# Layer-norm statistics, adjacency mask and normalisation rescheduled across the slots of the Vector engine's step

A Trainium2 kernel in raw Bass, reviewed for correctness before it was run.

## The reference

~~~python
import numpy as np
import jax
import jax.numpy as jnp
def _softmax(x, axis=-1):
    return jax.nn.softmax(x, axis=axis)
def _gelu(x):
    return jax.nn.gelu(x, approximate=True)
def _silu(x):
    return jax.nn.silu(x)
def _sigmoid(x):
    return jax.nn.sigmoid(x)
def _layernorm(x, axis=-1, eps=1e-05):
    m = jnp.mean(x, axis=axis, keepdims=True)
    v = jnp.var(x, axis=axis, keepdims=True)
    return (x - m) / jnp.sqrt(v + eps)
def _scatter_add(tgt, idx, src, axis=0):
    return tgt.at[idx].add(src)
def _segment_sum(src, seg, n):
    return jax.ops.segment_sum(src, seg, n)
kernel_name = 'mk_adj_preln_d1_adj_r2_4a29fc'
def setup_inputs(seed: int=0):
    np.random.seed(seed)
    _w = jnp.asarray
    def _rec_inputs():
        import jax
        import jax.numpy as jnp
        _gk = jax.random.key(seed)
        x = -0.0001538 + 1 * jax.random.normal(jax.random.fold_in(_gk, 1), (64, 128, 384), jnp.float32)
        _a = jax.random.bernoulli(jax.random.fold_in(_gk, 2), 0.015625, (64, 128, 128))
        _a = jnp.logical_or(_a, jnp.eye(128, dtype=bool))
        adj = _a
        return (x, adj)
    x, adj = _rec_inputs()
    def _L0_gnn_setup():
        import jax, jax.numpy as jnp
        import numpy as np
        B, S, H = (4, 1024, 384)
        NUM_HEADS = 6
        HEAD_SIZE = H // NUM_HEADS
        NEG = -9000000000000000.0
        def _heads(x):
            b, s, _ = x.shape
            return x.reshape(b, s, NUM_HEADS, HEAD_SIZE).transpose(0, 2, 1, 3)
        key = jax.random.key(seed)
        ks = jax.random.split(key, 10)
        seq_inputs = jax.random.normal(ks[0], (B, S, H), dtype=jnp.float32)
        gm = jax.random.randint(ks[1], (B, S, S), 0, 2) > 0
        graph_mask = gm | jnp.eye(S, dtype=bool)[None]
        sc = 1.0 / np.sqrt(H)
        Wq = jax.random.normal(ks[2], (H, H), dtype=jnp.float32) * sc
        bq = jnp.zeros((H,), dtype=jnp.float32)
        Wk = jax.random.normal(ks[3], (H, H), dtype=jnp.float32) * sc
        bk = jnp.zeros((H,), dtype=jnp.float32)
        Wv = jax.random.normal(ks[4], (H, H), dtype=jnp.float32) * sc
        bv = jnp.zeros((H,), dtype=jnp.float32)
        Wf = jax.random.normal(ks[5], (H, H), dtype=jnp.float32) * sc
        bf = jnp.zeros((H,), dtype=jnp.float32)
        return {'seq_inputs': seq_inputs, 'Wq': Wq, 'bq': bq, 'Wk': Wk, 'bk': bk, 'Wv': Wv, 'bv': bv, 'Wf': Wf, 'bf': bf, 'graph_mask': graph_mask}
    _L0_gnn_all = _L0_gnn_setup()
    _L0_gnn_in = {k: v for k, v in _L0_gnn_all.items() if k in ('Wq', 'bq', 'Wk', 'bk', 'Wv', 'bv', 'Wf', 'bf')}
    del _L0_gnn_all
    return {'x': x, 'adj': adj, 'L0_gnn_Wq': _L0_gnn_in['Wq'], 'L0_gnn_bq': _L0_gnn_in['bq'], 'L0_gnn_Wk': _L0_gnn_in['Wk'], 'L0_gnn_bk': _L0_gnn_in['bk'], 'L0_gnn_Wv': _L0_gnn_in['Wv'], 'L0_gnn_bv': _L0_gnn_in['bv'], 'L0_gnn_Wf': _L0_gnn_in['Wf'], 'L0_gnn_bf': _L0_gnn_in['bf']}
def reference(x, adj, L0_gnn_Wq, L0_gnn_bq, L0_gnn_Wk, L0_gnn_bk, L0_gnn_Wv, L0_gnn_bv, L0_gnn_Wf, L0_gnn_bf):
    import jax
    import jax.numpy as jnp
    def _L0_gnn_ref(seq_inputs, Wq, bq, Wk, bk, Wv, bv, Wf, bf, graph_mask):
        import jax, jax.numpy as jnp
        import numpy as np
        B, S, H = (4, 1024, 384)
        NUM_HEADS = 6
        HEAD_SIZE = H // NUM_HEADS
        NEG = -9000000000000000.0
        def _heads(x):
            b, s, _ = x.shape
            return x.reshape(b, s, NUM_HEADS, HEAD_SIZE).transpose(0, 2, 1, 3)
        q = _heads(seq_inputs @ Wq + bq)
        k = _heads(seq_inputs @ Wk + bk)
        v = _heads(seq_inputs @ Wv + bv)
        scores = jnp.einsum('bhqd,bhkd->bhqk', q, k) / np.sqrt(HEAD_SIZE)
        bias = jnp.where(graph_mask, 0.0, NEG)[:, None]
        probs = jax.nn.softmax(scores + bias, axis=-1)
        ctx = jnp.einsum('bhqk,bhkd->bhqd', probs, v)
        ctx = ctx.transpose(0, 2, 1, 3).reshape(seq_inputs.shape[0], seq_inputs.shape[1], H)
        return ctx @ Wf + bf
    h = jnp.maximum(_layernorm(x, axis=-1), 0.0)
    x = x + _L0_gnn_ref(h, L0_gnn_Wq, L0_gnn_bq, L0_gnn_Wk, L0_gnn_bk, L0_gnn_Wv, L0_gnn_bv, L0_gnn_Wf, L0_gnn_bf, adj)
    return x
_drawn_inputs = setup_inputs
def setup_inputs(seed=0):
    import zlib
    import numpy as np
    out = dict(_drawn_inputs(seed))
    spreads = {'L0_gnn_bq': (0.0, 0.672),
     'L0_gnn_bk': (0.0, 0.8),
     'L0_gnn_bv': (0.0, 0.1),
     'L0_gnn_bf': (0.0, 0.1)}
    factors = {}
    for name, (base, spread) in spreads.items():
        noise = np.random.default_rng([zlib.crc32(name.encode()), seed]).standard_normal(out[name].shape)
        drawn = base * np.exp(spread * noise) if base else spread * noise
        out[name] = jnp.asarray(drawn.astype(out[name].dtype))
    for name, factor in factors.items():
        out[name] = (out[name] * factor).astype(out[name].dtype)
    return out
~~~

## The kernel before

This version passed the check below.

~~~python
from contextlib import ExitStack
import concourse.bass as bass
from concourse import mybir
ALU = mybir.AluOpType
ACT = mybir.ActivationFunctionType
AX = mybir.AxisListType
F32 = mybir.dt.float32
F32R = mybir.dt.float32r
F16 = mybir.dt.float16
I32 = mybir.dt.int32
U8 = mybir.dt.uint8
P = 128
GRAPHS, N, H = 64, 128, 384
HEADS, D = 6, 64
C = H // P
B = 4
GROUPS = GRAPHS // B
HALVES = 2
K = HEADS // HALVES
T = B * HALVES
QK = 2 * C
EPS = 1e-5
NEG = -9000000000000000.0
SCALE = float(D) ** -0.5
TINY = 2.0 ** -100
EXPONENT_BITS = 0x7F800000
FIRST = (-2, -1, 0)
REPS = (GROUPS - 4) // 2
LAST = (GROUPS - 3, GROUPS - 2, GROUPS - 1)
FILL = {0: [("qk", 0)], 1: [("v", 0)], 2: [("qk", 1)], 3: [("v", 1)], 4: [("qk", 2)], 5: [("v", 2)],
        6: [("qk", 3)], 7: [("qk", 4)], 8: [("qk", 5)], 9: [("v", 3)]}
FILL_LATE = {5: [("ht", 0)], 6: [("ht", 1)], 7: [("ht", 2)], 8: [("ht", 3)]}
SLOTS = T + 2
BANK_USES = [("qk", 0), ("v", 0), ("qk", 1), ("v", 1), ("f", 0), ("qk", 2), ("v", 2), ("f", 1), ("ht", 0),
             ("qk", 3), ("ht", 1), ("qk", 4), ("f", 2), ("ht", 2), ("qk", 5), ("ht", 3), ("v", 3), ("f", 3)]
BANK = {use: n % 2 for n, use in enumerate(BANK_USES)}
def nth(per_group, group, item, i):
    return per_group * group + item + 1 + 2 * per_group * i
def loads(group, i):
    return 16 * (group // 2 + 1) + 16 * i
def attends(g):
    return 0 <= g < GROUPS
def projects(g):
    return 0 <= g + 1 < GROUPS
def norms(g):
    return 0 <= g + 2 < GROUPS
def build(nc, x, adj, wq, bq, wk, bk, wv, bv, wf, bf, out):
    x_v = x.rearrange("(g b) p h -> g p b h", b=B)
    adj_v = adj.rearrange("(g b) p k -> g p b k", b=B)
    out_v = out.rearrange("(g b) p h -> g p b h", b=B)
    ctx = ExitStack()
    with ctx:
        def sb(name, shape, dt=F32):
            return ctx.enter_context(nc.sbuf_tensor(name, shape, dt))
        def pb(name):
            return ctx.enter_context(nc.psum_tensor(name, [P, 512], F32))
        def sem(name):
            return ctx.enter_context(nc.semaphore(name))
        w_raw = [sb(f"w_raw{n}", [P, C, H]) for n in range(4)]
        w_hi = [sb(f"w_hi{n}", [P, C, H], F32R) for n in range(4)]
        w_lo = [sb(f"w_lo{n}", [P, C, H], F32R) for n in range(4)]
        bias_raw = sb("bias_raw", [P, 3, C])
        bias_qk = sb("bias_qk", [P, QK])
        bv_cols = sb("bv_cols", [P, C, P])
        bf_rows = sb("bf_rows", [P, H])
        b_out = sb("b_out", [P, H])
        wv_most = sb("wv_most", [P, 1])
        wv_most_all = sb("wv_most_all", [P, 1])
        wv_bound = sb("wv_bound", [P, 1])
        v_scale = sb("v_scale", [P, 1])
        v_unscale = sb("v_unscale", [P, 1])
        ident = sb("ident", [P, P])
        minus_half = sb("minus_half", [P, B])
        eps = sb("eps", [P, B])
        x_sb = [sb(f"x_sb{n}", [P, B, H]) for n in range(2)]
        x_bf = [sb(f"x_bf{n}", [P, B, H]) for n in range(2)]
        adj_sb = [sb(f"adj_sb{n}", [P, B, N], U8) for n in range(2)]
        mask = [sb(f"mask{n}", [P, B, N]) for n in range(2)]
        ht_hi = [sb(f"ht_hi{n}", [P, C, B * N], F32R) for n in range(2)]
        ht_lo = [sb(f"ht_lo{n}", [P, C, B * N], F32R) for n in range(2)]
        qkt = [sb(f"qkt{n}", [P, QK, B * N]) for n in range(2)]
        v_hi = [sb(f"v_hi{n}", [P, B, H], F16) for n in range(2)]
        v_lo = [sb(f"v_lo{n}", [P, B, H], F16) for n in range(2)]
        stats = sb("stats", [P, B, 6])
        moments = sb("moments", [P, B, 2])
        var_eps = sb("var_eps", [P, B])
        rstd = sb("rstd", [P, B])
        h_sb = sb("h_sb", [P, B, H])
        masked = [sb(f"masked{n}", [P, K, N]) for n in range(2)]
        neg_max = [sb(f"neg_max{n}", [P, K]) for n in range(2)]
        probs = [sb(f"probs{n}", [P, K, N]) for n in range(2)]
        pt_hi = [sb(f"pt_hi{n}", [P, K * N], F16) for n in range(2)]
        pt_lo = [sb(f"pt_lo{n}", [P, K * N], F16) for n in range(2)]
        sums = [sb(f"sums{n}", [P, HEADS]) for n in range(2)]
        inv_sums = [sb(f"inv_sums{n}", [P, HEADS]) for n in range(2)]
        ctx_sb = [sb(f"ctx_sb{n}", [P, H]) for n in range(2)]
        ct_hi = [sb(f"ct_hi{n}", [P, H], F32R) for n in range(2)]
        ct_lo = [sb(f"ct_lo{n}", [P, H], F32R) for n in range(2)]
        y_sb = [sb(f"y_sb{n}", [P, H]) for n in range(2)]
        ps_proj = [pb(f"ps_proj{n}") for n in range(2)]
        ps_scores = [pb(f"ps_scores{n}") for n in range(2)]
        ps_pt = [pb(f"ps_pt{n}") for n in range(2)]
        ps_ctx = pb("ps_ctx")
        ps_ct = pb("ps_ct")
        x_loaded = [sem(f"x_loaded{n}") for n in range(2)]
        adj_loaded = [sem(f"adj_loaded{n}") for n in range(2)]
        w_loaded = [sem(f"w_loaded{n}") for n in range(4)]
        bias_loaded = sem("bias_loaded")
        bf_loaded = sem("bf_loaded")
        y_stored = [sem(f"y_stored{n}") for n in range(2)]
        consts_set = sem("consts_set")
        wv_reduced = sem("wv_reduced")
        wv_reduced_all = sem("wv_reduced_all")
        v_scale_step = sem("v_scale_step")
        w_scaled = sem("w_scaled")
        w_hi_ready = sem("w_hi_ready")
        w_split = sem("w_split")
        biases_ready = sem("biases_ready")
        bv_projected = sem("bv_projected")
        b_out_ready = sem("b_out_ready")
        stats_ready = sem("stats_ready")
        moments_ready = sem("moments_ready")
        var_eps_ready = sem("var_eps_ready")
        rstd_ready = sem("rstd_ready")
        h_ready = sem("h_ready")
        x_bf_ready = sem("x_bf_ready")
        mask_ready = sem("mask_ready")
        h_transposed = sem("h_transposed")
        ht_hi_ready = sem("ht_hi_ready")
        ht_split = sem("ht_split")
        qk_projected = sem("qk_projected")
        qk_stored = sem("qk_stored")
        v_projected = sem("v_projected")
        v_hi_ready = sem("v_hi_ready")
        v_split = sem("v_split")
        scores_ready = sem("scores_ready")
        scores_masked = sem("scores_masked")
        max_ready = sem("max_ready")
        probs_ready = sem("probs_ready")
        probs_transposed = sem("probs_transposed")
        pt_hi_ready = sem("pt_hi_ready")
        pt_split = sem("pt_split")
        values_weighted = sem("values_weighted")
        sums_inverted = sem("sums_inverted")
        ctx_normalized = sem("ctx_normalized")
        ctx_transposed = sem("ctx_transposed")
        ct_hi_ready = sem("ct_hi_ready")
        ct_split = sem("ct_split")
        y_projected = sem("y_projected")
        y_ready = sem("y_ready")
        block = ctx.enter_context(nc.Block())
        @block.sync
        def _(sp):
            def load(group, i):
                par = group % 2
                if group >= 2:
                    sp.wait_ge(h_ready, nth(B, group - 2, B - 1, i))
                    sp.wait_ge(x_bf_ready, nth(1, group - 2, 0, i))
                    sp.wait_ge(mask_ready, nth(1, group - 2, 0, i))
                at = group + 2 * i
                sp.dma_start(x_sb[par][:], x_v[at, :, :, :]).then_inc(x_loaded[par], 16)
                sp.dma_start(adj_sb[par][:], adj_v[at, :, :, :]).then_inc(adj_loaded[par], 16)
            def step(g, i):
                if g + 3 < GROUPS:
                    load(g + 3, i)
                if attends(g):
                    for b in range(B):
                        sp.wait_ge(y_ready, nth(B, g, b, i))
                        sp.dma_start(out_v[g + 2 * i, :, b, :], y_sb[b % 2][:]).then_inc(y_stored[b % 2], 16)
            load(0, 0)
            for n, w in enumerate((wq, wk, wv, wf)):
                sp.dma_start(w_raw[n][:], w.rearrange("(c p) n -> p c n", p=P)).then_inc(w_loaded[n], 16)
            for g in FIRST:
                step(g, 0)
            with sp.Fori(0, REPS) as i:
                step(1, i)
                step(2, i)
            for g in LAST:
                step(g, 0)
            for n in range(2):
                sp.wait_ge(y_stored[n], 16 * GRAPHS // 2)
        @block.gpsimd
        def _(pool):
            def inverse_deviation(group, i):
                pool.wait_ge(moments_ready, nth(1, group, 0, i))
                nc.gpsimd.tensor_tensor(var_eps[:], moments[:, :, 1], eps[:], ALU.add).then_inc(var_eps_ready, 1)
                pool.wait_ge(var_eps_ready, nth(1, group, 0, i))
                if group >= 1:
                    pool.wait_ge(h_ready, nth(B, group - 1, B - 1, i))
                nc.gpsimd.tensor_tensor(rstd[:], var_eps[:], minus_half[:], ALU.pow).then_inc(rstd_ready, 1)
            def residual(group, i):
                par = group % 2
                pool.wait_ge(x_loaded[par], loads(group, i))
                if group >= 2:
                    pool.wait_ge(y_ready, nth(B, group - 2, B - 1, i))
                nc.gpsimd.tensor_tensor(x_bf[par][:], x_sb[par][:],
                                        b_out[:].unsqueeze(1).broadcast_to([P, B, H]), ALU.add)\
                    .then_inc(x_bf_ready, 1)
            def step(g, i):
                if norms(g):
                    inverse_deviation(g + 2, i)
                if projects(g):
                    residual(g + 1, i)
            nc.gpsimd.memset(minus_half[:], -0.5).then_inc(consts_set, 1)
            nc.gpsimd.memset(eps[:], EPS).then_inc(consts_set, 1)
            nc.gpsimd.memset(ident[:], 0.0).then_inc(consts_set, 1)
            pool.wait_ge(consts_set, 3)
            nc.gpsimd.affine_select(out=ident[:], in_=ident[:], compare_op=ALU.not_equal, fill=1.0, base=0,
                                    pattern=[[-1, P]], channel_multiplier=1).then_inc(consts_set, 1)
            step(FIRST[0], 0)
            pool.wait_ge(wv_reduced, 1)
            nc.gpsimd.partition_all_reduce(wv_most_all[:], wv_most[:], P, bass.bass_isa.ReduceOp.max)\
                .then_inc(wv_reduced_all, 1)
            pool.wait_ge(b_out_ready, 1)
            for g in FIRST[1:]:
                step(g, 0)
            with pool.Fori(0, REPS) as i:
                step(1, i)
                step(2, i)
            for g in LAST:
                step(g, 0)
        @block.scalar
        def _(act):
            def exponentials(g, t, i):
                b, half = divmod(t, HALVES)
                act.wait_ge(max_ready, nth(T, g, t, i))
                if g >= 1 or t >= 2:
                    act.wait_ge(probs_transposed, nth(T, g, t - 2, i))
                if g >= 1 or b >= 2:
                    act.wait_ge(sums_inverted, nth(B, g, b - 2, i))
                for k in range(K):
                    head = HALVES * k + half
                    last = nc.scalar.activation(probs[t % 2][:, k, :], masked[t % 2][:, k, :], ACT.Exp,
                                                bias=neg_max[t % 2][:, k:k + 1],
                                                accum_out=sums[b % 2][:, head:head + 1])
                last.then_inc(probs_ready, 1)
            def probs_hi(g, t, i):
                act.wait_ge(probs_transposed, nth(T, g, t, i))
                if g >= 1 or t >= 2:
                    act.wait_ge(values_weighted, nth(T, g, t - 2, i))
                nc.scalar.activation(pt_hi[t % 2][:], ps_pt[t % 2][:, 0:K * N], ACT.Copy).then_inc(pt_hi_ready, 1)
            def ctx_hi(g, b, i):
                act.wait_ge(ctx_transposed, nth(B, g, b, i))
                if g >= 1 or b >= 2:
                    act.wait_ge(y_projected, nth(B, g, b - 2, i))
                nc.scalar.activation(ct_hi[b % 2][:], ps_ct[:, 0:H], ACT.Copy).then_inc(ct_hi_ready, 1)
            def store_qk(group, j, i):
                act.wait_ge(qk_projected, nth(QK, group, j, i))
                if group == 0 and j == 0:
                    act.wait_ge(biases_ready, 1)
                if group >= 2 and j == 0:
                    act.wait_ge(scores_ready, nth(T, group - 2, T - 1, i))
                nc.scalar.activation(qkt[group % 2][:, j, :], ps_proj[BANK["qk", j]][:], ACT.Identity,
                                     bias=bias_qk[:, j:j + 1], scale=SCALE if j < C else 1.0)\
                    .then_inc(qk_stored, 1)
            def values_hi(group, b, i):
                act.wait_ge(v_projected, nth(B, group, b, i))
                if group >= 2 and b == 0:
                    act.wait_ge(values_weighted, nth(T, group - 2, T - 1, i))
                nc.scalar.activation(v_hi[group % 2][:, b, :], ps_proj[BANK["v", b]][:, 0:H], ACT.Copy)\
                    .then_inc(v_hi_ready, 1)
            def normed_hi(group, b, i):
                act.wait_ge(h_transposed, nth(B, group, b, i))
                if group >= 2 and b == 0:
                    act.wait_ge(qk_projected, nth(QK, group - 2, QK - 1, i))
                    act.wait_ge(v_projected, nth(B, group - 2, B - 1, i))
                nc.scalar.activation(ht_hi[group % 2][:, :, b * N:(b + 1) * N],
                                     ps_proj[BANK["ht", b]][:, 0:H].rearrange("p (c n) -> p c n", c=C),
                                     ACT.Relu).then_inc(ht_hi_ready, 1)
            def fill(g, uses, i):
                for kind, j in uses:
                    if kind == "qk" and projects(g):
                        store_qk(g + 1, j, i)
                    if kind == "v" and projects(g):
                        values_hi(g + 1, j, i)
                    if kind == "ht" and norms(g):
                        normed_hi(g + 2, j, i)
            def step(g, i):
                for n in range(SLOTS):
                    if attends(g):
                        if 1 <= n <= T:
                            probs_hi(g, n - 1, i)
                        if n % 2 and n >= 3:
                            ctx_hi(g, (n - 3) // 2, i)
                        if n < T:
                            exponentials(g, n, i)
                    fill(g, FILL[n], i)
                    fill(g, FILL_LATE.get(n, []), i)
            act.dma_start(bias_raw[:, 0, :], bq.rearrange("(c p) -> p c", p=P), allow_slow_non_contiguous=True)\
                .then_inc(bias_loaded, 16)
            act.dma_start(bias_raw[:, 1, :], bk.rearrange("(c p) -> p c", p=P), allow_slow_non_contiguous=True)\
                .then_inc(bias_loaded, 16)
            act.dma_start(bias_raw[:, 2, :], bv.rearrange("(c p) -> p c", p=P), allow_slow_non_contiguous=True)\
                .then_inc(bias_loaded, 16)
            act.dma_start(bf_rows[:], bf.partition_broadcast(P)).then_inc(bf_loaded, 16)
            step(FIRST[0], 0)
            for n in range(4):
                act.wait_ge(w_loaded[n], 16)
                if n >= 2:
                    act.wait_ge(w_scaled, n - 1)
                nc.scalar.activation(w_hi[n][:], w_raw[n][:], ACT.Copy).then_inc(w_hi_ready, 1)
            for g in FIRST[1:]:
                step(g, 0)
            with act.Fori(0, REPS) as i:
                step(1, i)
                step(2, i)
            for g in LAST:
                step(g, 0)
        @block.vector
        def _(dve):
            def statistics(group, i):
                dve.wait_ge(x_loaded[group % 2], loads(group, i))
                if group >= 1:
                    dve.wait_ge(moments_ready, nth(1, group - 1, 0, i))
                for b in range(B):
                    last = nc.vector.bn_stats(stats[:, b, :], x_sb[group % 2][:, b, :])
                last.then_inc(stats_ready, 1)
            def additive_mask(group, i):
                dve.wait_ge(adj_loaded[group % 2], loads(group, i))
                if group >= 2:
                    dve.wait_ge(scores_masked, nth(T, group - 2, T - 1, i))
                nc.vector.tensor_scalar(mask[group % 2][:], adj_sb[group % 2][:], -NEG, NEG, ALU.mult, ALU.add)\
                    .then_inc(mask_ready, 1)
            def wait_to_aggregate(group, i):
                dve.wait_ge(stats_ready, nth(1, group, 0, i))
                if group >= 1:
                    dve.wait_ge(h_ready, nth(B, group - 1, B - 1, i))
                    dve.wait_ge(var_eps_ready, nth(1, group - 1, 0, i))
            def aggregate(group):
                for b in range(B):
                    last = nc.vector.bn_aggr(moments[:, b, :], stats[:, b, :])
                last.then_inc(moments_ready, 1)
            def normalize(group, b, i):
                dve.wait_ge(rstd_ready, nth(1, group, 0, i))
                if group >= 1:
                    dve.wait_ge(h_transposed, nth(B, group - 1, b, i))
                nc.vector.tensor_scalar(h_sb[:, b, :], x_sb[group % 2][:, b, :], moments[:, b, 0:1],
                                        rstd[:, b:b + 1], ALU.subtract, ALU.mult).then_inc(h_ready, 1)
            def mask_and_max(g, t, i):
                dve.wait_ge(scores_ready, nth(T, g, t, i))
                dve.wait_ge(mask_ready, nth(1, g, 0, i))
                if g >= 1 or t >= 2:
                    dve.wait_ge(probs_ready, nth(T, g, t - 2, i))
                nc.vector.tensor_tensor(masked[t % 2][:],
                                        ps_scores[t % 2][:, 0:K * N].rearrange("p (k n) -> p k n", k=K),
                                        mask[g % 2][:, t // HALVES, :].unsqueeze(1).broadcast_to([P, K, N]),
                                        ALU.add).then_inc(scores_masked, 1)
                dve.wait_ge(scores_masked, nth(T, g, t, i))
                nc.vector.tensor_reduce(neg_max[t % 2][:], masked[t % 2][:], AX.X, ALU.max, negate=True)\
                    .then_inc(max_ready, 1)
            def probs_lo(g, t, i):
                dve.wait_ge(pt_hi_ready, nth(T, g, t, i))
                nc.vector.tensor_tensor(pt_lo[t % 2][:], ps_pt[t % 2][:, 0:K * N], pt_hi[t % 2][:], ALU.subtract)\
                    .then_inc(pt_split, 1)
            def normalize_ctx(g, b, i):
                dve.wait_ge(probs_ready, nth(T, g, HALVES * b + 1, i))
                if g >= 1 or b >= 2:
                    dve.wait_ge(ctx_normalized, nth(B, g, b - 2, i))
                nc.vector.reciprocal(inv_sums[b % 2][:], sums[b % 2][:]).then_inc(sums_inverted, 1)
                dve.wait_ge(sums_inverted, nth(B, g, b, i))
                dve.wait_ge(values_weighted, nth(T, g, HALVES * b + 1, i))
                if g >= 1 or b >= 2:
                    dve.wait_ge(ctx_transposed, nth(B, g, b - 2, i))
                nc.vector.tensor_tensor(ctx_sb[b % 2][:].rearrange("p (h d) -> p h d", h=HEADS),
                                        ps_ctx[:, 0:H].rearrange("p (h d) -> p h d", h=HEADS),
                                        inv_sums[b % 2][:].unsqueeze(2).broadcast_to([P, HEADS, D]),
                                        ALU.mult).then_inc(ctx_normalized, 1)
            def ctx_lo(g, b, i):
                dve.wait_ge(ct_hi_ready, nth(B, g, b, i))
                nc.vector.tensor_tensor(ct_lo[b % 2][:], ps_ct[:, 0:H], ct_hi[b % 2][:].bitcast(F32), ALU.subtract)\
                    .then_inc(ct_split, 1)
            def finish(g, b, i):
                dve.wait_ge(y_projected, nth(B, g, b, i))
                dve.wait_ge(x_bf_ready, nth(1, g, 0, i))
                if g >= 1 or b >= 2:
                    dve.wait_ge(y_stored[b % 2], 16 * (2 * g + b // 2) + 64 * i)
                nc.vector.tensor_tensor(y_sb[b % 2][:], ps_proj[BANK["f", b]][:, 0:H], x_bf[g % 2][:, b, :],
                                        ALU.add).then_inc(y_ready, 1)
            def values_lo(group, b, i):
                dve.wait_ge(v_hi_ready, nth(B, group, b, i))
                nc.vector.tensor_tensor(v_lo[group % 2][:, b, :], ps_proj[BANK["v", b]][:, 0:H],
                                        v_hi[group % 2][:, b, :], ALU.subtract).then_inc(v_split, 1)
            def normed_lo(group, b, i):
                dve.wait_ge(ht_hi_ready, nth(B, group, b, i))
                at = slice(b * N, (b + 1) * N)
                nc.vector.scalar_tensor_tensor(out=ht_lo[group % 2][:, :, at],
                                               in0=ps_proj[BANK["ht", b]][:, 0:H].rearrange("p (c n) -> p c n", c=C),
                                               scalar=0.0, in1=ht_hi[group % 2][:, :, at].bitcast(F32),
                                               op0=ALU.max, op1=ALU.subtract).then_inc(ht_split, 1)
            def fill(g, uses, i):
                for kind, j in uses:
                    if kind == "v" and projects(g):
                        values_lo(g + 1, j, i)
                    if kind == "ht" and norms(g):
                        normed_lo(g + 2, j, i)
            def step(g, i):
                for n in range(SLOTS):
                    if attends(g) and n < T:
                        mask_and_max(g, n, i)
                    if n == 0:
                        if norms(g):
                            statistics(g + 2, i)
                            wait_to_aggregate(g + 2, i)
                        if projects(g):
                            additive_mask(g + 1, i)
                        if norms(g):
                            aggregate(g + 2)
                    if attends(g):
                        if 1 <= n <= T:
                            probs_lo(g, n - 1, i)
                        if n % 2 and n >= 3:
                            ctx_lo(g, (n - 3) // 2, i)
                    fill(g, FILL[n], i)
                    if norms(g) and 3 <= n < 3 + B:
                        normalize(g + 2, n - 3, i)
                    if attends(g):
                        if n % 2 == 0 and n >= 2:
                            normalize_ctx(g, (n - 2) // 2, i)
                        if n % 2 and n >= 3:
                            finish(g, (n - 3) // 2, i)
                    fill(g, FILL_LATE.get(n, []), i)
            def split(n):
                dve.wait_ge(w_hi_ready, n + 1)
                nc.vector.tensor_tensor(w_lo[n][:], w_raw[n][:], w_hi[n][:].bitcast(F32), ALU.subtract)\
                    .then_inc(w_split, 1)
            step(FIRST[0], 0)
            dve.wait_ge(w_loaded[2], 16)
            nc.vector.tensor_reduce(wv_most[:], w_raw[2][:], AX.XY, ALU.max, apply_absolute_value=True)\
                .then_inc(wv_reduced, 1)
            split(0)
            split(1)
            dve.wait_ge(wv_reduced_all, 1)
            nc.vector.tensor_scalar(wv_bound[:], wv_most_all[:], TINY, None, ALU.max).then_inc(v_scale_step, 1)
            dve.wait_ge(v_scale_step, 1)
            nc.vector.tensor_scalar(v_scale[:].bitcast(I32), wv_bound[:].bitcast(I32), EXPONENT_BITS, None,
                                    ALU.bitwise_and).then_inc(v_scale_step, 1)
            dve.wait_ge(v_scale_step, 2)
            nc.vector.reciprocal(v_unscale[:], v_scale[:]).then_inc(v_scale_step, 1)
            dve.wait_ge(v_scale_step, 3)
            nc.vector.tensor_scalar(w_raw[2][:], w_raw[2][:], v_unscale[:, 0:1], None, ALU.mult).then_inc(w_scaled, 1)
            dve.wait_ge(w_loaded[3], 16)
            nc.vector.tensor_scalar(w_raw[3][:], w_raw[3][:], v_scale[:, 0:1], None, ALU.mult).then_inc(w_scaled, 1)
            dve.wait_ge(bias_loaded, 48)
            nc.vector.tensor_scalar(bias_qk[:, 0:C], bias_raw[:, 0, :], SCALE, None, ALU.mult)
            nc.vector.tensor_copy(bias_qk[:, C:QK], bias_raw[:, 1, :]).then_inc(biases_ready, 1)
            nc.vector.tensor_scalar(bv_cols[:], bias_raw[:, 2, :].unsqueeze(2).broadcast_to([P, C, P]),
                                    v_unscale[:, 0:1], None, ALU.mult).then_inc(biases_ready, 1)
            split(2)
            split(3)
            dve.wait_ge(bv_projected, 1)
            dve.wait_ge(bf_loaded, 16)
            nc.vector.tensor_tensor(b_out[:], ps_ct[:, 0:H], bf_rows[:], ALU.add).then_inc(b_out_ready, 1)
            for g in FIRST[1:]:
                step(g, 0)
            with dve.Fori(0, REPS) as i:
                step(1, i)
                step(2, i)
            for g in LAST:
                step(g, 0)
        @block.tensor
        def _(pe):
            last_use = {}
            def wait_for_bank(kind, j, group, i):
                bank = BANK[kind, j]
                if bank in last_use:
                    was, item, of = last_use[bank]
                    if was == "qk":
                        pe.wait_ge(qk_stored, nth(QK, of, item, i))
                    if was == "v":
                        pe.wait_ge(v_split, nth(B, of, item, i))
                    if was == "ht":
                        pe.wait_ge(ht_split, nth(B, of, item, i))
                    if was == "f":
                        pe.wait_ge(y_ready, nth(B, of, item, i))
                last_use[bank] = kind, j, group
                return ps_proj[bank]
            def three_passes(out, a_hi, a_lo, b_hi, b_lo, first, last):
                nc.tensor.matmul(out, a_hi, b_hi, start=first, stop=False)
                nc.tensor.matmul(out, a_hi, b_lo, start=False, stop=False)
                return nc.tensor.matmul(out, a_lo, b_hi, start=False, stop=last)
            def transpose_normed(group, b, i):
                pe.wait_ge(h_ready, nth(B, group, b, i))
                ps = wait_for_bank("ht", b, group, i)
                for c in range(C):
                    last = nc.tensor.transpose(ps[:, c * N:(c + 1) * N], h_sb[:, b, c * P:(c + 1) * P], ident[:])
                last.then_inc(h_transposed, 1)
            def project_qk(group, j, i):
                w, m = divmod(j, C)
                if j == 0:
                    pe.wait_ge(ht_split, nth(B, group, B - 1, i))
                ps = wait_for_bank("qk", j, group, i)
                hi, lo = ht_hi[group % 2], ht_lo[group % 2]
                at = slice(m * P, (m + 1) * P)
                for c in range(C):
                    last = three_passes(ps[:], w_hi[w][:, c, at], w_lo[w][:, c, at], hi[:, c, :], lo[:, c, :],
                                        c == 0, c == C - 1)
                last.then_inc(qk_projected, 1)
            def project_v(group, b, i):
                ps = wait_for_bank("v", b, group, i)
                hi, lo = ht_hi[group % 2], ht_lo[group % 2]
                at = slice(b * N, (b + 1) * N)
                for c in range(C):
                    last = three_passes(ps[:, 0:H], hi[:, c, at], lo[:, c, at], w_hi[2][:, c, :], w_lo[2][:, c, :],
                                        c == 0, c == C - 1)
                last.then_inc(v_projected, 1)
            def scores(g, t, i):
                b, half = divmod(t, HALVES)
                if t == 0:
                    pe.wait_ge(qk_stored, nth(QK, g, QK - 1, i))
                if g >= 1 or t >= 2:
                    pe.wait_ge(scores_masked, nth(T, g, t - 2, i))
                rows, at = slice(half * D, (half + 1) * D), slice(b * N, (b + 1) * N)
                for k in range(K):
                    last = nc.tensor.matmul(ps_scores[t % 2][:, k * N:(k + 1) * N], qkt[g % 2][rows, k, at],
                                            qkt[g % 2][rows, C + k, at], start=True, stop=True)
                last.then_inc(scores_ready, 1)
            def transpose_probs(g, t, i):
                pe.wait_ge(probs_ready, nth(T, g, t, i))
                if g >= 1 or t >= 2:
                    pe.wait_ge(pt_split, nth(T, g, t - 2, i))
                for k in range(K):
                    last = nc.tensor.transpose(ps_pt[t % 2][:, k * N:(k + 1) * N], probs[t % 2][:, k, :], ident[:])
                last.then_inc(probs_transposed, 1)
            def weigh_values(g, t, i):
                b, half = divmod(t, HALVES)
                pe.wait_ge(pt_split, nth(T, g, t, i))
                if t == 0:
                    pe.wait_ge(v_split, nth(B, g, B - 1, i))
                if half == 0 and (g >= 1 or b >= 1):
                    pe.wait_ge(ctx_normalized, nth(B, g, b - 1, i))
                for k in range(K):
                    head = HALVES * k + half
                    at, nodes = slice(head * D, (head + 1) * D), slice(k * N, (k + 1) * N)
                    last = three_passes(ps_ctx[:, at], pt_hi[t % 2][:, nodes], pt_lo[t % 2][:, nodes],
                                        v_hi[g % 2][:, b, at], v_lo[g % 2][:, b, at], True, True)
                last.then_inc(values_weighted, 1)
            def transpose_ctx(g, b, i):
                pe.wait_ge(ctx_normalized, nth(B, g, b, i))
                if g == 0 and b == 0:
                    pe.wait_ge(b_out_ready, 1)
                else:
                    pe.wait_ge(ct_split, nth(B, g, b - 1, i))
                for c in range(C):
                    last = nc.tensor.transpose(ps_ct[:, c * P:(c + 1) * P], ctx_sb[b % 2][:, c * P:(c + 1) * P],
                                               ident[:])
                last.then_inc(ctx_transposed, 1)
            def project_out(g, b, i):
                pe.wait_ge(ct_split, nth(B, g, b, i))
                if g == 0 and b == 0:
                    pe.wait_ge(w_split, 4)
                ps = wait_for_bank("f", b, g, i)
                for c in range(C):
                    at = slice(c * P, (c + 1) * P)
                    last = three_passes(ps[:, 0:H], ct_hi[b % 2][:, at], ct_lo[b % 2][:, at],
                                        w_hi[3][:, c, :], w_lo[3][:, c, :], c == 0, c == C - 1)
                last.then_inc(y_projected, 1)
            def fill(g, uses, i):
                for kind, j in uses:
                    if kind == "qk" and projects(g):
                        project_qk(g + 1, j, i)
                    if kind == "v" and projects(g):
                        project_v(g + 1, j, i)
                    if kind == "ht" and norms(g):
                        transpose_normed(g + 2, j, i)
            def step(g, i):
                for n in range(SLOTS):
                    if attends(g) and n < T - 1:
                        scores(g, n + 1, i)
                    if projects(g) and n == SLOTS - 1:
                        scores(g + 1, 0, i)
                    if attends(g):
                        if 1 <= n <= T:
                            transpose_probs(g, n - 1, i)
                        if n % 2 and n >= 3:
                            transpose_ctx(g, (n - 3) // 2, i)
                    fill(g, FILL[n], i)
                    if attends(g):
                        if 1 <= n <= T:
                            weigh_values(g, n - 1, i)
                        if n % 2 and n >= 3:
                            project_out(g, (n - 3) // 2, i)
                    fill(g, FILL_LATE.get(n, []), i)
            pe.wait_ge(consts_set, 4)
            step(FIRST[0], 0)
            pe.wait_ge(biases_ready, 2)
            pe.wait_ge(w_scaled, 2)
            for c in range(C):
                last = nc.tensor.matmul(ps_ct[:, 0:H], bv_cols[:, c, :], w_raw[3][:, c, :],
                                        start=c == 0, stop=c == C - 1)
            last.then_inc(bv_projected, 1)
            pe.wait_ge(w_split, 3)
            for g in FIRST[1:]:
                step(g, 0)
            with pe.Fori(0, REPS) as i:
                step(1, i)
                step(2, i)
            for bank, (kind, j, group) in last_use.items():
                last_use[bank] = kind, j, group + 2 * (REPS - 1)
            for g in LAST:
                step(g, 0)
_INS = ["x", "adj", "L0_gnn_Wq", "L0_gnn_bq", "L0_gnn_Wk", "L0_gnn_bk", "L0_gnn_Wv", "L0_gnn_bv", "L0_gnn_Wf",
        "L0_gnn_bf"]
def kernel(**inputs):
    import numpy as _np
    import concourse.bacc as _bacc
    from concourse import mybir as _mybir
    from concourse.bass_utils import run_bass_kernel_spmd as _run
    nc = _bacc.Bacc("TRN2", target_bir_lowering=False, num_devices=1)
    arrays, args = {}, []
    for name in _INS:
        a = _np.ascontiguousarray(inputs[name])
        arrays[f"in_{name}"] = a
        args.append(nc.dram_tensor(f"in_{name}", a.shape, _mybir.dt.from_np(a.dtype), kind="ExternalInput").ap())
    y = nc.dram_tensor("y", (GRAPHS, N, H), _mybir.dt.float32, kind="ExternalOutput").ap()
    build(nc, *args, y)
    r = _run(nc, [arrays], core_ids=[0])
    return r.results[0]["y"]
~~~

## The change

The Vector engine used to run all four `bn_stats`, the additive mask and the aggregation for the coming groups in slot 0 of a step, holding up the attention work behind them. The change spreads the statistics over slots 0 to 2, one graph per instruction, using a `STATISTICS` table. Mask and aggregation move to slot 2, and normalisation moves to slots 4 to 7. `stats_ready` now counts one increment per graph instead of one per group, and the aggregation waits for the group's fourth.

~~~diff
--- before.py
+++ after.py
@@ -30,8 +30,11 @@
 FILL = {0: [("qk", 0)], 1: [("v", 0)], 2: [("qk", 1)], 3: [("v", 1)], 4: [("qk", 2)], 5: [("v", 2)],
         6: [("qk", 3)], 7: [("qk", 4)], 8: [("qk", 5)], 9: [("v", 3)]}
 FILL_LATE = {5: [("ht", 0)], 6: [("ht", 1)], 7: [("ht", 2)], 8: [("ht", 3)]}
 SLOTS = T + 2
+STATISTICS = {0: [0], 1: [1, 2], 2: [3]}
+AGGREGATE = 2
+NORMALIZE = (4, 5, 6, 7)
 BANK_USES = [("qk", 0), ("v", 0), ("qk", 1), ("v", 1), ("f", 0), ("qk", 2), ("v", 2), ("f", 1), ("ht", 0),
              ("qk", 3), ("ht", 1), ("qk", 4), ("f", 2), ("ht", 2), ("qk", 5), ("ht", 3), ("v", 3), ("f", 3)]
 BANK = {use: n % 2 for n, use in enumerate(BANK_USES)}
 def nth(per_group, group, item, i):
@@ -307,23 +310,22 @@
             for g in LAST:
                 step(g, 0)
         @block.vector
         def _(dve):
-            def statistics(group, i):
-                dve.wait_ge(x_loaded[group % 2], loads(group, i))
-                if group >= 1:
-                    dve.wait_ge(moments_ready, nth(1, group - 1, 0, i))
-                for b in range(B):
-                    last = nc.vector.bn_stats(stats[:, b, :], x_sb[group % 2][:, b, :])
-                last.then_inc(stats_ready, 1)
+            def statistics(group, b, i):
+                if b == 0:
+                    dve.wait_ge(x_loaded[group % 2], loads(group, i))
+                    if group >= 1:
+                        dve.wait_ge(moments_ready, nth(1, group - 1, 0, i))
+                nc.vector.bn_stats(stats[:, b, :], x_sb[group % 2][:, b, :]).then_inc(stats_ready, 1)
             def additive_mask(group, i):
                 dve.wait_ge(adj_loaded[group % 2], loads(group, i))
                 if group >= 2:
                     dve.wait_ge(scores_masked, nth(T, group - 2, T - 1, i))
                 nc.vector.tensor_scalar(mask[group % 2][:], adj_sb[group % 2][:], -NEG, NEG, ALU.mult, ALU.add)\
                     .then_inc(mask_ready, 1)
             def wait_to_aggregate(group, i):
-                dve.wait_ge(stats_ready, nth(1, group, 0, i))
+                dve.wait_ge(stats_ready, nth(B, group, B - 1, i))
                 if group >= 1:
                     dve.wait_ge(h_ready, nth(B, group - 1, B - 1, i))
                     dve.wait_ge(var_eps_ready, nth(1, group - 1, 0, i))
             def aggregate(group):
@@ -396,24 +398,25 @@
             def step(g, i):
                 for n in range(SLOTS):
                     if attends(g) and n < T:
                         mask_and_max(g, n, i)
-                    if n == 0:
-                        if norms(g):
-                            statistics(g + 2, i)
-                            wait_to_aggregate(g + 2, i)
-                        if projects(g):
-                            additive_mask(g + 1, i)
-                        if norms(g):
-                            aggregate(g + 2)
                     if attends(g):
                         if 1 <= n <= T:
                             probs_lo(g, n - 1, i)
                         if n % 2 and n >= 3:
                             ctx_lo(g, (n - 3) // 2, i)
                     fill(g, FILL[n], i)
-                    if norms(g) and 3 <= n < 3 + B:
-                        normalize(g + 2, n - 3, i)
+                    if norms(g):
+                        for b in STATISTICS.get(n, []):
+                            statistics(g + 2, b, i)
+                        if n == AGGREGATE:
+                            wait_to_aggregate(g + 2, i)
+                    if projects(g) and n == AGGREGATE:
+                        additive_mask(g + 1, i)
+                    if norms(g) and n == AGGREGATE:
+                        aggregate(g + 2)
+                    if norms(g) and n in NORMALIZE:
+                        normalize(g + 2, NORMALIZE.index(n), i)
                     if attends(g):
                         if n % 2 == 0 and n >= 2:
                             normalize_ctx(g, (n - 2) // 2, i)
                         if n % 2 and n >= 3:
~~~

## The check

The check is the build for the chip, then a run in the instruction-level simulator with its race detector on. The run must end, and the outputs must be finite and agree with the reference within bounds. The ways it can end:

A. it passes
B. a data race: two accesses to the same memory (SBUF, PSUM or DRAM) that nothing orders, a PSUM bank conflict among them
C. a semaphore race: a wait that different increments can meet, or an increment or clear that is not ordered with a wait and can change what the wait sees
D. deadlock or hang: instructions wait on each other for ever, whether the build finds the cycle, the simulator stops, or the run times out
E. NaN or inf turns up in an output or on the way
F. wrong values: finite, but they differ from the reference by more than the check allows
G. a read of memory that was never written or still holds another tile's data, or an access out of bounds
H. the build refuses the kernel: no space, an operand or instruction that the hardware rules do not allow, or a check of the builder such as low-precision accumulation
I. the chip stops the program with an error

## The review, before the run

Only the Vector stream changes. The moved instructions (`bn_stats`, `bn_aggr`, the mask `tensor_scalar`, the normalising `tensor_scalar`) touch SBUF alone, so the PSUM bank sequence is as before. The risks are the new count, the reuse of single buffers, and a wait cycle created by the later positions.

**`stats_ready` counts.** Each `bn_stats` adds 1, so a group adds 4. The wait is `nth(B, group, B - 1, i)`, which is 4·group + 4 + 8i.
- Steps -2, -1 and 0 handle groups 0 to 2 and leave 12.
- In the loop, `step(1, i)` handles group 3+2i and waits for 16+8i. The count is 12+8i before its four increments, so the wait is exact. `step(2, i)` waits for 20+8i, also exact.
- After six trips the count is 60. Step 13 handles group 15 and waits for 64.
- No other engine waits on this semaphore.

**`stats`, one copy.** `statistics(g+2, 0)` waits for `moments_ready` of group g+1, so the previous aggregation has finished reading. Graphs 1 to 3 follow on the same in-order queue. `STATISTICS` names 0, 1, 2, 3 once each, and graph 3 is issued in slot 2 ahead of `wait_to_aggregate`.

**`moments`, `var_eps`, `rstd`.** `aggregate(g+2)` still follows waits on `h_ready` of (g+1, 3) and `var_eps_ready` of g+1, so both readers of `moments` are done. Overwriting `var_eps` needs `moments_ready` of g+2. That follows `h_ready` of g+1, which follows `rstd_ready` of g+1, so the old `pow` has finished. `rstd` keeps its own `h_ready` wait.

**`mask` and `adj_sb`.** `additive_mask(g+1)` in slot 2 waits for `adj_loaded` and for the last `scores_masked` of g-1. Its first reader is `mask_and_max(g+1, 0)` in the next step, which waits on `mask_ready`. The reload of `adj_sb` waits on `mask_ready` too.

**`x_sb`.** `load(g+3)` waits for `h_ready` of (g+1, 3), `x_bf_ready` and `mask_ready`. The statistics come before normalisation in the Vector queue, so every reader is covered.

**`h_sb`.** `normalize(g+2, b)` runs in slot 4+b and waits for `h_transposed` of (g+1, b). The PE transposes (g+2, b) in the late fill of slot 5+b, and the Vector `normed_lo` comes in the late fill of that same slot. The lead falls from two slots to one but remains positive for all four graphs: 4<5, 5<6, 6<7, 7<8.

**Wait cycles.** This is the place that deserves the least trust, because `moments_ready` and `mask_ready` now come in slot 2 and three queues hang on them.
- Pool step g begins with `moments_ready` of g+2. It then does `residual(g+1)`, which needs `y_ready` of g-1, finished in the previous step.
- SP issues `load(g+3)` only after `mask_ready` and `x_bf_ready` of g+1, and only then stores group g. The first y of group g is produced in slot 3. `finish(g, 2)` in slot 7 is the first to need a store of this group. Both come after slot 2.
- `statistics(g+2, 0)` in slot 0 needs `load(g+2)`, released after slot 2 of step g-1.
- Before slot 2, Vector also needs scores, probabilities and `values_lo(g+1, 0)`. Their PE and ACT producers do not wait for this step's moments or mask.
- Slot 5 on the PE ends with `transpose_normed(g+2, 0)`. It needs `h_ready` from Vector slot 4 and bank 0 released by `values_lo(g+1, 2)`, issued earlier in Vector slot 5.

**Edges.** Step -2 has `norms` only, with `x_loaded[0]` from `load(0)`. Step -1 does `values_lo(0, 0)` in slot 1 before aggregating group 1. That needs the weights and group 0's `ht_split`, which do not need group 1's moments. Step 14 has no norms but still builds mask 15, with `loads(15, 0)` = 128 from eight loads. Step 15 does neither.

**Numerics and shapes.** The operations, operands and dtypes are identical. Only their positions move, so results should match the previous version.

Chances: A 95%, B 1.5%, C 0.5%, D 2%, E 0.2%, F 0.4%, G 0.2%, H 0.1%, I 0.1%.

Forecast: A

## The result

The version passed the check.

## Which parts matter

Each of these was run through the same check:

- the change without its part at lines 325 to 325 (from `dve.wait_ge(stats_ready, nth(1, group, 0, i))`) of the kernel before: failed with a data race ("RaceCondition: Single-core race (core 0) / READ(stats) without proper synchronization with prior op WRITE(stats) which is DVE instruction #2, but this READ is only synchronized with DVE instructions through #1. / Prior Instruction I-1107 : DVE BNStats out=[dt.float32@stats_set+6:[[24, 128], [1, 6]]] in=[dt.float32@x_sb0_set+384:[[1536, 128], [1, 384]]]  update:S[stats_ready]++1")

## Why

The change alters one count and several positions. The run with the old threshold settles the count. The positions rest on reading and on the pass.

**The count.** Each `bn_stats` now ends in `.then_inc(stats_ready, 1)`, so a group adds 4. The wait became `dve.wait_ge(stats_ready, nth(B, group, B - 1, i))`, which is 4·group + 4 + 8i. Groups 0 to 2 leave 12. Trip i of the loop waits for 16 + 8i and then 20 + 8i, and group 15 waits for 64. All increments come from one in-order queue, so only the fourth of a group can bring the count there.

With `nth(1, group, 0, i)` left in place, group 0 waits for 1. In step -2 the Vector engine issues graph 0 in slot 0 as its first instruction and graph 1 in slot 1 as its second. A wait for 1 covers only the first. The tool reports exactly that: the write is "DVE instruction #2", the read "is only synchronized with DVE instructions through #1", and the output `stats_set+6` is graph 1's six columns. By count, group 1 would wait for 2 when at least 4 had already arrived, so that wait would order nothing of group 1. That run stopped before showing this.

Reader and writer share an engine here, and the order is still needed. The Trainium skill, "VectorE: DVE Perf Modes", says that the flush after each operation does not make a same-engine read after write safe.

**Reuse of `stats`.** Graph 0 waits for `moments_ready` of the previous group, and graphs 1 to 3 stand behind that wait in the same queue. Keeping the wait under `if b == 0` is therefore enough. Without it an indirect order would remain: `normalize` of the previous group, earlier in the Vector queue, waits for `rstd_ready`, which Pool raises only after that group's `moments_ready`. That was not run.

**`moments` and its reader on Pool.** `wait_to_aggregate` keeps `h_ready` of (group - 1, 3) and `var_eps_ready` of group - 1. Both readers have finished before `aggregate` writes.

**Slots of the normalisation.** In Vector order, `normalize` of graph b stands in slot 4 + b. The late fill of slot 5 + b holds `normed_lo` of the same graph, which waits through ACT and PE for that `normalize`. The producer comes first. With `NORMALIZE` at 6 to 9, `normed_lo` would stand first in the queue and wait for a `normalize` behind it, which is a deadlock; not run.

**Slot of the aggregation and mask.** `aggregate` in slot 2 precedes `normalize` in slot 4, which waits for `rstd_ready` and so for Pool and the moments. The SP queue holds `load(g + 3)`, which waits for `mask_ready` of g + 1, ahead of the stores of group g. `finish(g, 2)` in slot 7 waits for the first of those stores. A mask moved behind that point would close a cycle; not run.

**Not settled.** Only the threshold was tried alone. No run isolates the slot numbers or the reuse waits, and nothing shown says whether the new schedule is faster.

## On a chip

No chip run is shown, so timing there and any gain in speed stay open. By the code, the moved instructions touch only SBUF and so add no PSUM bank pairing. Same-engine reads of the kind that the Trainium skill, "VectorE: DVE Perf Modes", measured as stale without a semaphore are, for the moved instructions, ordered by the waits on `stats_ready`, `moments_ready` (through `rstd_ready`) and `mask_ready`.

## The review in hindsight

The forecast was right. The step that decided it was the recount of `stats_ready`: "a group adds 4", the threshold "4·group + 4 + 8i", and the check of the prologue's 12, both loop steps, and the final 64. The run with the old threshold failed on that very dependence, so the count was the right thing to work out with numbers.

The review also placed each `normalize` against its transpose slot by slot (4<5, 5<6, 6<7, 7<8) and followed the SP queue from `mask_ready` to the stores. Those are places where a move could have closed a cycle. It gave its least trust to such cycles. The one failing run shown broke on the count instead, but no run tried a wrong slot, so this does not show the ranking to be mistaken.

No step in it contradicts the code or the runs.

## What to carry to other kernels

When an increment moves from the last of several instructions to each of them, rework every wait on that semaphore with numbers, including the prologue and each loop trip. A threshold left at the old scale is met early, and the run above shows a data race from it even though writer and reader share one engine. The Trainium skill, "VectorE: DVE Perf Modes", likewise says that program order on the Vector engine does not make a read after write safe.
